# Layer-norm inverse standard deviation: epsilon and scaling folded into the variance reductions, the whole root iteration moved to GpSimd with a new polynomial, and the semaphores and DVE schedule around it

A Trainium2 kernel in raw Bass, reviewed for correctness before it was run.

## The reference

~~~python
import numpy as np
import jax
import jax.numpy as jnp
def _softmax(x, axis=-1):
    return jax.nn.softmax(x, axis=axis)
def _gelu(x):
    return jax.nn.gelu(x, approximate=True)
def _silu(x):
    return jax.nn.silu(x)
def _sigmoid(x):
    return jax.nn.sigmoid(x)
def _layernorm(x, axis=-1, eps=1e-05):
    m = jnp.mean(x, axis=axis, keepdims=True)
    v = jnp.var(x, axis=axis, keepdims=True)
    return (x - m) / jnp.sqrt(v + eps)
def _scatter_add(tgt, idx, src, axis=0):
    return tgt.at[idx].add(src)
def _segment_sum(src, seg, n):
    return jax.ops.segment_sum(src, seg, n)
kernel_name = 'mk_vit_tower_d1_tok_img768_r4_055f72'
def setup_inputs(seed: int=0):
    np.random.seed(seed)
    _w = jnp.asarray
    def _rec_inputs():
        import jax
        import jax.numpy as jnp
        _rk = jax.random.key(seed)
        x = -0.000147625 + 0.999875 * jax.random.normal(jax.random.fold_in(_rk, 1), (64, 12, 224, 224), jnp.float32)
        return x
    x = _rec_inputs()
    def _L0_tok_setup():
        import jax, jax.numpy as jnp
        import numpy as np
        IMG = 224
        PATCH = 16
        EMBED = 192
        C = 12
        B = 64
        key = jax.random.key(seed)
        k1, k2 = jax.random.split(key)
        x = jax.random.normal(k1, (B, C, IMG, IMG), dtype=jnp.float32)
        channel_weights = jax.random.normal(k2, (C, EMBED), dtype=jnp.float32)
        return {'x': x, 'channel_weights': channel_weights}
    _L0_tok_all = _L0_tok_setup()
    _L0_tok_in = {k: v for k, v in _L0_tok_all.items() if k in ('channel_weights',)}
    del _L0_tok_all
    def _L0_attn_setup():
        import math
        import jax, jax.numpy as jnp
        import numpy as np
        B, N, D_IN, D_OUT = (8, 512, 192, 192)
        key = jax.random.key(seed)
        k1, k2, k3 = jax.random.split(key, 3)
        x = jax.random.normal(k1, (B, N, D_IN), dtype=jnp.float32)
        W_qkv = jax.random.normal(k2, (D_IN, 3 * D_OUT), dtype=jnp.float32) * (1.0 / math.sqrt(D_IN))
        b_qkv = jax.random.normal(k3, (3 * D_OUT,), dtype=jnp.float32) * 0.02
        return {'x': x, 'W_qkv': W_qkv, 'b_qkv': b_qkv}
    _L0_attn_all = _L0_attn_setup()
    _L0_attn_in = {k: v for k, v in _L0_attn_all.items() if k in ('W_qkv', 'b_qkv')}
    del _L0_attn_all
    def _L0_ffn_setup():
        import math
        import jax, jax.numpy as jnp
        import numpy as np
        EMBED_CHOICES = [96, 144, 192]
        RATIO_CHOICES = [2, 3, 4]
        E_MAX = 192
        H_MAX = 768
        def new_gelu(x):
            c = math.sqrt(2.0 / math.pi)
            return 0.5 * x * (1.0 + jnp.tanh(c * (x + 0.044715 * x * x * x)))
        def _mixed_coeffs(alpha_e, alpha_r):
            h_idx = jnp.arange(H_MAX)
            d_idx = jnp.arange(E_MAX)
            C0 = jnp.zeros((H_MAX, E_MAX), jnp.float32)
            c0b = jnp.zeros((H_MAX,), jnp.float32)
            C1 = jnp.zeros((E_MAX, H_MAX), jnp.float32)
            c1b = jnp.zeros((E_MAX,), jnp.float32)
            for i, e in enumerate(EMBED_CHOICES):
                m_in = (d_idx < e).astype(jnp.float32)
                for j, r in enumerate(RATIO_CHOICES):
                    a = alpha_e[i] * alpha_r[j]
                    m_out = (h_idx < r * e).astype(jnp.float32)
                    C0 = C0 + a * (m_out[:, None] * m_in[None, :])
                    c0b = c0b + a * m_out
                    C1 = C1 + a * (m_in[:, None] * m_out[None, :])
                    c1b = c1b + a * m_in
            return (C0, c0b, C1, c1b)
        key = jax.random.key(seed)
        ks = jax.random.split(key, 6)
        x = jax.random.normal(ks[0], (8, 512, E_MAX), jnp.float32)
        w_fc = jax.random.normal(ks[1], (H_MAX, E_MAX), jnp.float32) * 0.02
        b_fc = jnp.zeros((H_MAX,), jnp.float32)
        w_proj = jax.random.normal(ks[2], (E_MAX, H_MAX), jnp.float32) * 0.02
        b_proj = jnp.zeros((E_MAX,), jnp.float32)
        alpha_e = jax.nn.softmax(jax.random.normal(ks[3], (3,), jnp.float32))
        alpha_r = jax.nn.softmax(jax.random.normal(ks[4], (3,), jnp.float32))
        return {'x': x, 'w_fc': w_fc, 'b_fc': b_fc, 'w_proj': w_proj, 'b_proj': b_proj, 'alpha_e': alpha_e, 'alpha_r': alpha_r}
    _L0_ffn_all = _L0_ffn_setup()
    _L0_ffn_in = {k: v for k, v in _L0_ffn_all.items() if k in ('w_fc', 'b_fc', 'w_proj', 'b_proj', 'alpha_e', 'alpha_r')}
    del _L0_ffn_all
    return {'x': x, 'L0_tok_channel_weights': _L0_tok_in['channel_weights'], 'L0_attn_W_qkv': _L0_attn_in['W_qkv'], 'L0_attn_b_qkv': _L0_attn_in['b_qkv'], 'L0_ffn_w_fc': _L0_ffn_in['w_fc'], 'L0_ffn_b_fc': _L0_ffn_in['b_fc'], 'L0_ffn_w_proj': _L0_ffn_in['w_proj'], 'L0_ffn_b_proj': _L0_ffn_in['b_proj'], 'L0_ffn_alpha_e': _L0_ffn_in['alpha_e'], 'L0_ffn_alpha_r': _L0_ffn_in['alpha_r']}
def reference(x, L0_tok_channel_weights, L0_attn_W_qkv, L0_attn_b_qkv, L0_ffn_w_fc, L0_ffn_b_fc, L0_ffn_w_proj, L0_ffn_b_proj, L0_ffn_alpha_e, L0_ffn_alpha_r):
    import jax
    import jax.numpy as jnp
    def _L0_tok_ref(x, channel_weights):
        import jax, jax.numpy as jnp
        import numpy as np
        IMG = 224
        PATCH = 16
        EMBED = 192
        C = 12
        B = 64
        Bb, Cc, H, W = x.shape
        K = PATCH
        n = H // K
        pooled = x.reshape(Bb, Cc, n, K, n, K).sum(axis=(3, 5))
        out = jnp.einsum('bcij,ce->bije', pooled, channel_weights)
        return out.reshape(Bb, n * n, EMBED)
    def _L0_attn_ref(x, W_qkv, b_qkv):
        import math
        import jax, jax.numpy as jnp
        import numpy as np
        B, N, D_IN, D_OUT = (8, 512, 192, 192)
        d_out = D_OUT
        qkv = jnp.einsum('bnd,de->bne', x, W_qkv) + b_qkv
        q = qkv[:, :, :d_out]
        k = qkv[:, :, d_out:2 * d_out]
        v = qkv[:, :, 2 * d_out:3 * d_out]
        scale = 1.0 / math.sqrt(d_out)
        scores = jnp.einsum('bqd,bkd->bqk', q, k) * scale
        attn = jax.nn.softmax(scores, axis=-1)
        context = jnp.einsum('bqk,bkd->bqd', attn, v)
        return context
    def _L0_ffn_ref(x, w_fc, b_fc, w_proj, b_proj, alpha_e, alpha_r):
        import math
        import jax, jax.numpy as jnp
        import numpy as np
        EMBED_CHOICES = [96, 144, 192]
        RATIO_CHOICES = [2, 3, 4]
        E_MAX = 192
        H_MAX = 768
        def new_gelu(x):
            c = math.sqrt(2.0 / math.pi)
            return 0.5 * x * (1.0 + jnp.tanh(c * (x + 0.044715 * x * x * x)))
        def _mixed_coeffs(alpha_e, alpha_r):
            h_idx = jnp.arange(H_MAX)
            d_idx = jnp.arange(E_MAX)
            C0 = jnp.zeros((H_MAX, E_MAX), jnp.float32)
            c0b = jnp.zeros((H_MAX,), jnp.float32)
            C1 = jnp.zeros((E_MAX, H_MAX), jnp.float32)
            c1b = jnp.zeros((E_MAX,), jnp.float32)
            for i, e in enumerate(EMBED_CHOICES):
                m_in = (d_idx < e).astype(jnp.float32)
                for j, r in enumerate(RATIO_CHOICES):
                    a = alpha_e[i] * alpha_r[j]
                    m_out = (h_idx < r * e).astype(jnp.float32)
                    C0 = C0 + a * (m_out[:, None] * m_in[None, :])
                    c0b = c0b + a * m_out
                    C1 = C1 + a * (m_in[:, None] * m_out[None, :])
                    c1b = c1b + a * m_in
            return (C0, c0b, C1, c1b)
        C0, c0b, C1, c1b = _mixed_coeffs(alpha_e, alpha_r)
        W0 = w_fc * C0
        b0 = b_fc * c0b
        h = jnp.einsum('bte,he->bth', x, W0) + b0
        h = new_gelu(h)
        W1 = w_proj * C1
        b1 = b_proj * c1b
        out = jnp.einsum('bth,eh->bte', h, W1) + b1
        return out
    h = _L0_tok_ref(x, L0_tok_channel_weights)
    h = h + _L0_attn_ref(_layernorm(h, axis=-1), L0_attn_W_qkv, L0_attn_b_qkv)
    h = h + _L0_ffn_ref(_layernorm(h, axis=-1), L0_ffn_w_fc, L0_ffn_b_fc, L0_ffn_w_proj, L0_ffn_b_proj, L0_ffn_alpha_e, L0_ffn_alpha_r)
    return h
_drawn_inputs = setup_inputs
def setup_inputs(seed=0):
    import zlib
    import numpy as np
    out = dict(_drawn_inputs(seed))
    spreads = {'L0_ffn_b_fc': (0.0, 0.8), 'L0_ffn_b_proj': (0.0, 2.0)}
    factors = {'L0_attn_W_qkv': 8.0,
     'L0_attn_b_qkv': 31.481,
     'L0_ffn_w_fc': 8.0,
     'L0_ffn_w_proj': 8.0,
     'L0_ffn_alpha_e': 8.0,
     'L0_ffn_alpha_r': 8.0}
    for name, (base, spread) in spreads.items():
        noise = np.random.default_rng([zlib.crc32(name.encode()), seed]).standard_normal(out[name].shape)
        drawn = base * np.exp(spread * noise) if base else spread * noise
        out[name] = jnp.asarray(drawn.astype(out[name].dtype))
    for name, factor in factors.items():
        out[name] = (out[name] * factor).astype(out[name].dtype)
    return out
~~~

## The kernel before

This version passed the check below.

Parts that the change does not touch are left out, as marked.

~~~python
from contextlib import ExitStack
import numpy as np
import concourse.bass as bass
from concourse import mybir
F32 = mybir.dt.float32
F32R = mybir.dt.float32r
I32 = mybir.dt.int32
ALU = mybir.AluOpType
ACT = mybir.ActivationFunctionType
AX = mybir.AxisListType
IMAGES, CHANNELS, SIDE = 64, 12, 224
PATCH = 16
GRID = SIDE // PATCH
TOKENS = GRID * GRID
EMBED = 192
HIDDEN = 768
EPS = 1e-5
EMBED_CHOICES = (96, 144, 192)
RATIO_CHOICES = (2, 3, 4)
MIXES = len(EMBED_CHOICES) * len(RATIO_CHOICES)
GROUP = 4
GROUPS = IMAGES // GROUP
Q = 32
HALF = TOKENS // 2
PLANES = 16
TILES = GROUP * CHANNELS // PLANES
RUNS, RUN = 4, PATCH // 4
HALF_GRID = GRID // 2
PIECES = ((0, 2), (2, 4), (4, 6), (6, 7))
E2 = EMBED // 2
HT = HIDDEN // 128
PAIR_TOKENS = 2 * TOKENS
GROUP_TOKENS = GROUP * TOKENS
OUT_TILES = 7
TILE_TOKENS = GROUP_TOKENS // OUT_TILES
TILES_A = 4
COLS_A, COLS_B = TILES_A * TILE_TOKENS, (OUT_TILES - TILES_A) * TILE_TOKENS
PAIRS = (OUT_TILES + 1) // 2
CHUNKS = OUT_TILES * HIDDEN // 128
ONE_P = CHANNELS
CTX = CHANNELS
ONE_U = 2 * CHANNELS
BASIS = ONE_U + 1
ONE_F = BASIS
MAX_P = Q - 1
COLS = GROUP * CHANNELS
SEL_AT = 128
MASK_G = SEL_AT + TILES * 2 * COLS
MASK_S = MASK_G + 128
ONE_B, LO_W = MASK_S + 128, MASK_S + 256
FULL = LO_W + 1
ROW_P, ROW_C, ROW_ONE_U, ROW_ONE_P, ROW_ONE_F, ROW_IN = 0, 128, 256, 384, 512, 640
ROW_OUT = ROW_IN + EMBED
ROW_48 = ROW_OUT + HIDDEN
ROWS = ROW_48 + COLS
PAIR_MASK = TILES * 2 * 128
PAIRED = PAIR_MASK + COLS
SLOTS = len(PIECES) * TILES
LAG = 4
MAGIC = float(0x5F3759DF)
STEPS = 72
SEND_SLOTS = (47, 50)
PE_ORDER = {
    "loop": {
        "sum_rows": (54, 73), "turn_phat": 100, "apply_a": 103, "scores": 106, "turn_max": 112, "scores_t": 115,
        "weigh": 122, "turn_context": 130, "turn_u": 134, "apply_g2": 138, "turn_u_four": 160, "turn_uhat": 183,
        "hidden": (191, 195, 199, 203, 208, 218, 225, 227, 234, 237, 243, 246),
        "project": (228, 229, 230, 231, 233, 235, 236, 238, 239, 240, 241, 242, 245, 248, 249, 251, 252, 253, 254,
            257, 258, 260, 261, 262, 264, 265, 268, 269, 272, 273, 276, 277, 279, 281, 288, 291, 292, 293, 294, 295,
# ... lines 70 to 72 left out
ACT_ORDER = {
# ... lines 74 to 78 left out
}
POOL_ORDER = {
    "inverse_roots": 3,
    "loop": {
        "scale_p": 76, "scale_u": 151, "p_into_u": 82, "split_u": 144,
        "low_part": (157, 158, 159, 160, 217, 218, 221, 222, 224, 225, 227, 228),
    },
}
DVE_ORDER = {
    "statistics": 3,
    "loop": {
        "reduce": (0, 4, 5, 6, 7, 8, 11, 12, 13, 14, 15, 17), "maxima": (81, 82), "context": 88, "norm1": 73,
        "norm2": 146,
    },
}
PE_SETUP = {"basis": (0, 0), "coef": (0, 1), "gram": (0, 2), "w1": (0, 71), "w0t": (0, 71), "resid": (1, 31),
            "f": ((1, 34), (1, 43), (1, 43), (1, 58), (1, 58), (1, 62))}
ACT_SETUP = {"coef": (0, 0), "basis": (0, 1), "w1": (1, 8), "w0t": (1, 8), "f": (1, 25)}
DVE_SETUP = {"gram": (0, 0), "scores": (0, 8), "basis": (0, 8), "g2": (0, 14),
             "biases": (0, 17), "resid": (1, 11), "f": (1, 18)}
POOL_SETUP = {"wproj": (0, 0), "w1": (1, 10), "w0t": (1, 10)}
def constants():
    full = np.zeros((128, FULL), np.float32)
    full[:, :128] = np.eye(128)
    plane, half = np.arange(128) // (2 * RUNS), np.arange(128) // RUNS % 2
    for t in range(TILES):
        for p in range(128):
            full[p, SEL_AT + COLS * (2 * t + half[p]) + PLANES * t + plane[p]] = 1.0
    block = np.kron(np.eye(GROUP), np.ones((Q, Q)))
    full[:, MASK_G:MASK_G + 128] = block / EMBED
    full[:, MASK_S:MASK_S + 128] = block / np.sqrt(EMBED)
    for b in range(GROUP):
        full[Q * b + ONE_P, ONE_B + Q * b + MAX_P] = 1.0
    quadrant = np.arange(128) // Q
    full[:, LO_W] = -(quadrant // 2)
    rows = np.zeros((CHANNELS, ROWS), np.float32)
    for b in range(GROUP):
        for c in range(CHANNELS):
            rows[c, ROW_P + Q * b + c] = 1.0
            rows[c, ROW_C + Q * b + CTX + c] = 1.0
            rows[c, ROW_48 + CHANNELS * b + c] = 1.0
        rows[0, ROW_ONE_U + Q * b + ONE_U] = 1.0
        rows[0, ROW_ONE_P + Q * b + ONE_P] = 1.0
        rows[0, ROW_ONE_F + Q * b + ONE_F] = 1.0
    for i, e in enumerate(EMBED_CHOICES):
        for j, r in enumerate(RATIO_CHOICES):
            k = len(RATIO_CHOICES) * i + j
            rows[k, ROW_IN:ROW_IN + e] = 1.0
            rows[k, ROW_OUT:ROW_OUT + r * e] = 1.0
    paired = np.zeros((COLS, PAIRED), np.float32)
    for t in range(TILES):
        for p in range(128):
            paired[PLANES * t + plane[p], 128 * (2 * t + half[p]) + p] = 1.0
    paired[:, PAIR_MASK:] = np.kron(np.eye(GROUP), np.ones((CHANNELS, CHANNELS))) / EMBED
    return full, rows, paired
def build(nc, x, cw, wqkv, bqkv, wfc, bfc, wproj, bproj, alpha_e, alpha_r, const_full, const_rows, const_paired, out):
    with ExitStack() as ctx:
        def sb(name, shape, dt=F32):
            return ctx.enter_context(nc.sbuf_tensor(name, shape, dt))
        def sem(name):
            return ctx.enter_context(nc.semaphore(name))
        cf = sb("cf", [128, FULL])
        cr = sb("cr", [CHANNELS, ROWS])
        cw_sb = sb("cw_sb", [CHANNELS, EMBED])
        cw_mean = sb("cw_mean", [CHANNELS, 1])
        cwc = sb("cwc", [CHANNELS, EMBED])
        wqkv_sb = sb("wqkv_sb", [E2, 2, 3 * EMBED])
        bqkv_sb = sb("bqkv_sb", [1, 3 * EMBED])
# ... lines 147 to 157 left out
        score_mat = sb("score_mat", [128, 128])
        g2 = sb("g2", [128, 128])
        resid_hi = sb("resid_hi", [128, EMBED], F32R)
        resid_stack = sb("resid_stack", [128, EMBED], F32R)
# ... lines 162 to 164 left out
        xs = sb("xs", [128, TILES, HALF_GRID, RUN * SIDE])
        pooled = [sb("pooled0", [128, TILES, HALF]), sb("pooled1", [128, TILES, HALF])]
        p_tok = sb("p_tok", [HALF, 2, GROUP, CHANNELS])
        context_rows = sb("context_rows", [128, TOKENS])
        u_tok = sb("u_tok", [HALF, 2, GROUP, Q])
        phat_tok = sb("phat_tok", [HALF, 2, GROUP, Q])
        u_four = sb("u_four", [HALF, 2, GROUP, 4, Q])
        uhat_tok = sb("uhat_tok", [HALF, 2, GROUP, BASIS])
        uhat_four = sb("uhat_four", [HALF, 2, GROUP, 4, Q])
        prod = sb("prod", [HALF, 2, 2, GROUP, BASIS])
        stat = sb("stat", [HALF, 4, 2, 2 * GROUP])
        newton = sb("newton", [HALF, 2, 2 * GROUP])
        phat_rows = sb("phat_rows", [128, TOKENS])
        b_rows = sb("b_rows", [128, TOKENS])
        probs_t = sb("probs_t", [HALF, GROUP, 2, TOKENS])
        three_halves = sb("three_halves", [HALF, 2, 2 * GROUP])
        zero = sb("zero", [128, 1])
        row_inv = sb("row_inv", [HALF, 2, GROUP])
        warmed = sb("warmed", [128, 2 * GROUPS])
        u_rows = sb("u_rows", [128, TOKENS])
        u_stack = [sb("u_stack0", [128, GROUP_TOKENS], F32R), sb("u_stack1", [128, GROUP_TOKENS], F32R)]
        uhat_stack = sb("uhat_stack", [128, GROUP_TOKENS], F32R)
        h_f32 = sb("h_f32", [128, 4, COLS_A])
        h_hi = sb("h_hi", [128, HT, GROUP_TOKENS], F32R)
        h_lo = sb("h_lo", [128, HT, GROUP_TOKENS], F32R)
        out_sb = sb("out_sb", [128, 2, OUT_TILES, EMBED])
        coef = probs_t[0:E2].rearrange("p b h k -> p (b h k)")[:, 0:2 * HIDDEN].rearrange("p (k h) -> p k h", k=2)
        w0t = h_f32[0:E2].rearrange("p s c -> p (s c)")[:, 0:2 * HIDDEN].rearrange("p (k h) -> p k h", k=2)
        cwt = prod[0:E2].rearrange("p n h b r -> p (n h b r)")[:, 0:256].rearrange("p (k c) -> p k c", k=2)
        wfc_sb = out_sb[:, 0, 0:HT, :]
        paired_sb = h_f32[0:COLS].rearrange("p s c -> p (s c)")[:, 0:PAIRED]
# ... lines 196 to 200 left out
        ps = ctx.enter_context(nc.psum_tensor("ps", [128, 8, 512], F32))
        HB, OB = 4, 6
# ... lines 203 to 213 left out
        setup_pool = sem("setup_pool")
        setup_pool_self = sem("setup_pool_self")
        scored = sem("scored")
        reduced = sem("reduced")
        pool_summed = sem("pool_summed")
        p_tok_ready = sem("p_tok_ready")
        norm1_multiplied = sem("norm1_multiplied")
        norm1_summed = sem("norm1_summed")
        norm2_multiplied = sem("norm2_multiplied")
        norm2_summed = sem("norm2_summed")
        stat_steps = sem("stat_steps")
        newton_steps = sem("newton_steps")
        phat_tok_ready = sem("phat_tok_ready")
        phat_turned = sem("phat_turned")
        phat_rows_ready = sem("phat_rows_ready")
        b_summed = sem("b_summed")
        b_rows_ready = sem("b_rows_ready")
        scores_ready = sem("scores_ready")
        max_ready = sem("max_ready")
        max_turned = sem("max_turned")
        max_rows_ready = sem("max_rows_ready")
# ... lines 235 to 276 left out
        POOL_WPROJ, POOL_W0T, POOL_W1 = range(1, 4)
        block = ctx.enter_context(nc.Block())
        def first(n):
            return is_step(n, 0)
        def order(table, m):
# ... lines 282 to 284 left out
        def run(iteration):
            for n in range(GROUPS + LAG):
                iteration(n, {k for k in range(LAG + 1) if 0 <= n - k < GROUPS})
        @block.sync
        def _(sp):
            def load(n, slot):
# ... lines 291 to 297 left out
            def send(m, part):
                sp.wait_ge(out_taken, PAIRS * m + 2 * part + 2)
                tiles = (slice(0, TILES_A), slice(TILES_A, OUT_TILES))[part]
                sp.dma_start(out_tiles[m, columns[part]].rearrange("(m t) e -> m t e", m=TILE_TOKENS),
                             out_sb[0:TILE_TOKENS, m % 2, tiles]).then_inc(out_sent[m % 2], 16)
            def iteration(n, on, loads=True):
                for slot in range(SLOTS):
                    if loads:
                        reload(n + 1, slot)
                    for part in range(2):
                        k, at = divmod(SEND_SLOTS[part], SLOTS)
                        if slot == at and k in on:
                            send(n - k, part)
            sp.dma_start(cw_sb[:], cw).then_inc(cw_landed, 16)
# ... lines 312 to 330 left out
            for half in range(2):
                sp.wait_ge(out_sent[half], 16 * GROUPS)
        @block.vector
        def _(dve):
            def reduce_piece(n, slot):
                t, piece = divmod(slot, len(PIECES))
                low, high = PIECES[piece]
                dve.wait_ge(x_landed[slot], 16 * (high - low) * n + 16 * (high - low))
                if piece == 0 and n >= 2:
                    dve.wait_ge(pool_summed, 2 * n - 2)
                rows = xs[:, t, low:high, :].rearrange("p i (r j k) -> p i j r k", r=RUN, k=PATCH)
                dve.tensor_reduce(pooled[n % 2][:, t, GRID * low:GRID * high].rearrange("p (i j) -> p i j", j=GRID), rows,
                                  AX.XY, ALU.add).then_inc(reduced, 1)
            def norm1(m):
                if first(m):
                    dve.wait_ge(setup_pool_self, 10)
                dve.wait_ge(p_tok_ready, m + 1)
                gram = ps[0:HALF, 0, 0:4 * COLS].rearrange("p (h g b r) -> p h g b r", h=2, g=2, b=GROUP)
                dve.tensor_tensor(prod[:, 0, :, :, 0:CHANNELS], p_tok[:], gram[:, :, 1],
                                  ALU.mult).then_inc(norm1_multiplied, 1)
                dve.wait_ge(norm1_multiplied, m + 1)
                dve.tensor_reduce(stat[:, 0, 0, :], prod[:, 0, :, :, 0:CHANNELS].rearrange("p h b r -> p (h b) r"),
                                  AX.X, ALU.add).then_inc(norm1_summed, 1)
            def norm2(m):
                dve.wait_ge(g2_summed, m + 1)
                gram2 = ps[0:HALF, 1, 0:256].rearrange("p (h b r) -> p h b r", h=2, b=GROUP)
                dve.tensor_tensor(prod[:, 1], u_tok[:, :, :, 0:BASIS], gram2[:, :, :, 0:BASIS],
                                  ALU.mult).then_inc(norm2_multiplied, 1)
                dve.wait_ge(norm2_multiplied, m + 1)
                dve.tensor_reduce(stat[:, 0, 1, :], prod[:, 1].rearrange("p h b r -> p (h b) r"),
                                  AX.X, ALU.add).then_inc(norm2_summed, 1)
            def statistics(n, on):
                if 1 in on:
                    dve.wait_ge(norm1_summed, n)
                if 2 in on:
                    dve.wait_ge(norm2_summed, n - 1)
                dve.tensor_scalar(stat[:, 1], stat[:, 0], EPS, None, ALU.add).then_inc(stat_steps, 1)
                dve.wait_ge(stat_steps, 2 * n - 1)
                dve.tensor_scalar(stat[:, 3], stat[:, 1], -0.5, None, ALU.mult)
                dve.tensor_scalar(stat[:, 2].bitcast(I32), stat[:, 1].bitcast(I32), -0.5, MAGIC,
                                  ALU.mult, ALU.add).then_inc(stat_steps, 1)
            def maxima(m, pair):
                b = slice(2 * pair, 2 * pair + 2)
                dve.wait_ge(scores_ready, 4 * m + 2 * pair + 2)
                dve.tensor_reduce(phat_tok[:, :, b, MAX_P].rearrange("p h b -> p b h"),
                                  ps[0:HALF, b, 0:PAIR_TOKENS].rearrange("p b (h k) -> p b h k", h=2),
                                  AX.X, ALU.max, negate=True).then_inc(max_ready, 1)
            def context(m):
                dve.wait_ge(context_ready, m + 1)
                if not first(m):
                    dve.wait_ge(uhat_scaled, 2 * m)
                sums = ps[0:HALF, 1, 256:512].rearrange("p (h b r) -> p h b r", h=2, b=GROUP)
                dve.reciprocal(row_inv[:], sums[:, :, :, ONE_P]).then_inc(row_inv_ready, 1)
                dve.wait_ge(row_inv_ready, m + 1)
                dve.tensor_tensor(u_tok[:, :, :, CTX:ONE_U], sums[:, :, :, 0:CHANNELS],
                                  row_inv[:].unsqueeze(3).broadcast_to([HALF, 2, GROUP, CHANNELS]),
                                  ALU.mult).then_inc(u_tok_ready, 1)
            def setup_centre():
                dve.wait_ge(cw_landed, 16)
                dve.tensor_reduce(cw_mean[:], cw_sb[:], AX.X, ALU.add, negate=True).then_inc(setup_dve, 1)
                dve.wait_ge(setup_dve, 1)
                dve.tensor_scalar(cw_mean[:], cw_mean[:], 1.0 / EMBED, None, ALU.mult).then_inc(setup_dve, 1)
                dve.wait_ge(setup_dve, 2)
                dve.tensor_scalar(cwc[:], cw_sb[:], cw_mean[:], None, ALU.add).then_inc(setup_dve, 1)
                dve.wait_ge(mix_landed, 32)
                dve.tensor_tensor(mix[:], alpha_sb[:, 0:1], alpha_sb[:, 1:2], ALU.mult).then_inc(setup_dve, 1)
                dve.wait_ge(setup_dve, 4)
                dve.wait_ge(cr_landed, 16)
                dve.tensor_scalar(mix_in[:], cr[0:MIXES, ROW_IN:ROW_IN + EMBED], mix[:], None,
                                  ALU.mult).then_inc(setup_dve, 1)
            def setup_gram():
                dve.wait_ge(cf_landed, 32)
                dve.tensor_copy(sel_gram[:, :, :, 0, :].rearrange("p t h c -> p (t h) c"),
                                cf[:, SEL_AT:MASK_G].rearrange("p (t c) -> p t c", c=COLS))
                dve.wait_ge(setup_pe, PE_G1)
                dve.tensor_tensor(gram_48[:], ps[0:COLS, 0, 0:COLS], paired_sb[:, PAIR_MASK:],
                                  ALU.mult).then_inc(setup_dve, 1)
            def setup_scores():
                dve.wait_ge(setup_pe, PE_A)
                dve.tensor_tensor(score_mat[:], ps[:, 1, 0:128], cf[:, MASK_S:MASK_S + 128],
                                  ALU.mult).then_inc(scored, 1)
                dve.wait_ge(scored, 1)
                dve.tensor_tensor(score_mat[:], score_mat[:], cf[:, ONE_B:ONE_B + 128], ALU.add).then_inc(setup_dve, 1)
            def setup_basis():
                dve.wait_ge(setup_pe, PE_BASIS)
                dve.tensor_copy(basis_sb, ps[:, 0, 0:EMBED]).then_inc(setup_dve, 1)
                dve.wait_ge(setup_dve, 8)
                dve.tensor_reduce(basis_mean[:], basis_sb, AX.X, ALU.add, negate=True).then_inc(setup_dve, 1)
                dve.wait_ge(setup_dve, 9)
                dve.tensor_scalar(basis_mean[:], basis_mean[:], 1.0 / EMBED, None, ALU.mult).then_inc(setup_dve, 1)
                dve.wait_ge(setup_dve, 10)
                dve.tensor_scalar(basis_c, basis_sb, basis_mean[:], None, ALU.add).then_inc(setup_dve, 1)
            def setup_g2():
                dve.wait_ge(setup_pe, PE_G2)
                dve.tensor_tensor(g2[:], ps[:, 1, 0:128], cf[:, MASK_G:MASK_G + 128], ALU.mult).then_inc(setup_dve, 1)
            def setup_biases():
                dve.wait_ge(setup_pe, PE_MIX)
                dve.wait_ge(wfc_landed, 32)
                dve.wait_ge(wproj_landed, 32)
                for k in range(2):
                    dve.tensor_tensor(bfc_sb[0:1, 384 * k:384 * (k + 1)], bfc_sb[0:1, 384 * k:384 * (k + 1)],
                                      ps[0:1, 4 + k, 0:384], ALU.mult)
                dve.tensor_tensor(bproj_sb, bproj_sb, ps[0:1, 6, 0:EMBED], ALU.mult).then_inc(setup_dve, 1)
            def setup_resid():
                dve.wait_ge(setup_pe, PE_RESID)
                dve.tensor_copy(resid_hi[:], ps[:, 7, 0:EMBED]).then_inc(scored, 1)
                dve.wait_ge(scored, 2)
                dve.scalar_tensor_tensor(
                    out=resid_stack[:], in0=resid_hi[:].bitcast(F32), scalar=cf[:, LO_W:LO_W + 1],
                    in1=ps[:, 7, 0:EMBED], op0=ALU.mult, op1=ALU.add).then_inc(setup_dve, 1)
            def setup_f():
                dve.wait_ge(setup_act, ACT_FHI)
                for k in range(2):
                    last = dve.scalar_tensor_tensor(
                        out=f_stack[:, 384 * k:384 * (k + 1)], in0=f_hi[:, 384 * k:384 * (k + 1)].bitcast(F32),
                        scalar=cf[:, LO_W:LO_W + 1], in1=ps[:, 4 + k, 0:384], op0=ALU.mult, op1=ALU.add)
                last.then_inc(setup_dve, 1)
            SETUP = {"gram": setup_gram, "scores": setup_scores, "basis": setup_basis, "g2": setup_g2,
                     "biases": setup_biases, "resid": setup_resid, "f": setup_f}
            def iteration(n, on):
                for step in range(STEPS):
                    for k in sorted(on, reverse=True):
                        m, now = n - k, STEPS * k + step
                        at = order(DVE_ORDER, m)
                        for slot in range(SLOTS):
                            if now == at["reduce"][slot]:
                                reduce_piece(m, slot)
                        for pair in range(2):
                            if now == at["maxima"][pair]:
                                maxima(m, pair)
                        if now == at["context"]:
                            context(m)
                        if now == at["norm1"]:
                            norm1(m)
                        if now == at["norm2"]:
                            norm2(m)
                    if step == DVE_ORDER["statistics"] and (1 in on or 2 in on):
                        statistics(n, on)
                    for piece, build_piece in SETUP.items():
                        if is_step(n, DVE_SETUP[piece][0]) and step == DVE_SETUP[piece][1]:
                            build_piece()
            setup_centre()
            run(iteration)
        @block.tensor
        def _(pe):
            def mm(o, a, b, start=True, stop=True):
                return pe.matmul(o, a, b, start=start, stop=stop)
# ... lines 478 to 593 left out
            def apply_a(m):
                pe.wait_ge(phat_rows_ready, m + 1)
                mm(ps[:, 0, 0:TOKENS], score_mat[:], phat_rows[:]).then_inc(b_summed, 1)
            def scores(m):
                pe.wait_ge(b_rows_ready, m + 1)
                if not first(m):
# ... lines 600 to 698 left out
            SETUP = {"basis": setup_basis, "coef": setup_coef, "gram": setup_gram, "w0t": setup_w0t, "w1": setup_w1, "resid": setup_resid}
            def iteration(n, on):
                for step in range(STEPS):
                    for k in sorted(on, reverse=True):
                        m, now = n - k, STEPS * k + step
                        at = order(PE_ORDER, m)
                        if now == at["sum_rows"][0]:
# ... lines 706 to 710 left out
                        if now == at["apply_a"]:
                            apply_a(m)
                        if now == at["scores"]:
                            scores(m)
                        if now == at["turn_max"]:
                            turn_max(m)
# ... lines 717 to 736 left out
                    for piece, build_piece in SETUP.items():
                        if is_step(n, PE_SETUP[piece][0]) and step == PE_SETUP[piece][1]:
                            build_piece()
                    for part in range(6):
                        if is_step(n, PE_SETUP["f"][part][0]) and step == PE_SETUP["f"][part][1]:
                            setup_f(part)
            setup()
            run(iteration)
        @block.scalar
        def _(act):
            def setup():
                act.wait_ge(setup_pool_self, 10)
                act.wait_ge(setup_pe, PE_CWT)
                act.copy(cwt_48[:], ps[0:E2, 2, 0:2 * COLS].rearrange("p (k c) -> p k c", k=2))
                act.copy(cwt, ps[0:E2, 0, 0:256].rearrange("p (k c) -> p k c", k=2))
                act.copy(cwt_ctx[:], ps[0:E2, 0, 256:512].rearrange("p (k c) -> p k c", k=2)).then_inc(setup_act, 1)
                act.wait_ge(setup_pe, PE_ROWS)
                act.copy(sel_gram[:, :, :, 1, :].rearrange("p t h c -> p (t h) c"),
                         ps[:, 1, 0:2 * TILES * COLS].rearrange("p (t c) -> p t c", c=COLS)).then_inc(setup_act, 1)
                act.wait_ge(setup_pe, PE_QKT)
                act.copy(qkt[:], ps[0:E2, 3, :].rearrange("p (j c) -> p j c", j=4)).then_inc(setup_act, 1)
# ... lines 758 to 778 left out
            def copy_p_tok(m):
                act.wait_ge(pool_summed, 2 * m + 2)
                if not first(m):
                    act.wait_ge(p_in_u_ready, m)
                sums = ps[0:HALF, 0, 0:4 * COLS].rearrange("p (h g c) -> p h g c", h=2, g=2)
# ... lines 784 to 793 left out
            def exponentials(m):
                if first(m):
                    act.wait_ge(setup_pool, POOL_W0T)
                for b in range(GROUP):
# ... lines 798 to 836 left out
            def take_out(f, pair):
                tiles = slice(2 * pair, min(2 * pair + 2, OUT_TILES))
                act.wait_ge(out_summed, OUT_TILES * f + tiles.stop)
                if pair == 0 and f >= 2:
                    act.wait_ge(out_sent[f % 2], 32 * (f // 2))
                summed = ps[0:TILE_TOKENS, OB + pair % 2, :].rearrange("p (t c) -> p t c", t=2)
                act.copy(out_sb[0:TILE_TOKENS, f % 2, tiles, :],
                         summed[:, 0:tiles.stop - tiles.start, 0:EMBED]).then_inc(out_taken, 1)
            SETUP = {"coef": setup_coef, "basis": setup_basis, "w0t": setup_w0t, "w1": setup_w1, "f": setup_f}
            def iteration(n, on):
                for step in range(STEPS):
                    for k in sorted(on, reverse=True):
                        m, now = n - k, STEPS * k + step
                        at = order(ACT_ORDER, m)
                        if now == at["copy_p_tok"]:
# ... lines 852 to 878 left out
                    for piece, build_piece in SETUP.items():
                        if is_step(n, ACT_SETUP[piece][0]) and step == ACT_SETUP[piece][1]:
                            build_piece()
            setup()
            run(iteration)
        @block.gpsimd
        def _(pool):
            def halves(a):
                return a[:].rearrange("p h b c r -> p (h b) c r")
            def setup():
                pool.memset(stat[:], 1.0).then_inc(setup_pool_self, 1)
                pool.memset(phat_tok[:], 0.0).then_inc(setup_pool_self, 1)
                pool.memset(u_tok[:], 0.0).then_inc(setup_pool_self, 1)
                pool.memset(uhat_four[:], 0.0).then_inc(setup_pool_self, 1)
                pool.memset(u_four[:], 0.0).then_inc(setup_pool_self, 1)
                pool.wait_ge(setup_pool_self, 5)
                pool.memset(phat_tok[:, :, :, ONE_P:ONE_P + 1], 1.0).then_inc(setup_pool_self, 1)
                pool.memset(u_tok[:, :, :, ONE_U:ONE_U + 1], 1.0).then_inc(setup_pool_self, 1)
                pool.memset(halves(uhat_four)[:, :, 0::2, ONE_F:ONE_F + 1], 1.0).then_inc(setup_pool_self, 1)
                pool.memset(zero[:], 0.0).then_inc(setup_pool_self, 1)
                pool.memset(three_halves[:], 1.5).then_inc(setup_pool_self, 1)
                pool.wait_ge(setup_pool_self, 10)
            def setup_wproj():
                pool.wait_ge(setup_act, ACT_COEF)
                pool.wait_ge(wproj_landed, 32)
                pool.tensor_tensor(wproj_sb[:], wproj_sb[:], coef, ALU.mult).then_inc(setup_pool, 1)
            def setup_w0t():
                pool.wait_ge(setup_act, ACT_W0T)
                pool.tensor_tensor(w0t, w0t, coef, ALU.mult).then_inc(setup_pool, 1)
            def setup_w1():
                pool.wait_ge(setup_act, ACT_W1)
                pool.tensor_tensor(w1_lo[:], w1_f32, w1_hi[:].bitcast(F32), ALU.subtract).then_inc(setup_pool, 1)
            inv_std = stat[:, 2].rearrange("p k (h b) -> p k h b", h=2)
            def inverse_roots(n):
                at = 12 * (n - 1)
                pool.wait_ge(stat_steps, 2 * n)
                h, y = stat[:, 3], stat[:, 2]
                for step in range(3):
                    pool.tensor_tensor(newton[:], y, y, ALU.mult).then_inc(newton_steps, 1)
                    pool.wait_ge(newton_steps, at + 4 * step + 1)
                    pool.tensor_tensor(newton[:], newton[:], h, ALU.mult).then_inc(newton_steps, 1)
                    pool.wait_ge(newton_steps, at + 4 * step + 2)
                    pool.tensor_tensor(newton[:], newton[:], three_halves[:], ALU.add).then_inc(newton_steps, 1)
                    pool.wait_ge(newton_steps, at + 4 * step + 3)
                    pool.tensor_tensor(y, y, newton[:], ALU.mult).then_inc(newton_steps, 1)
                    pool.wait_ge(newton_steps, at + 4 * step + 4)
            def scale_p(m):
                if not first(m):
                    pool.wait_ge(context_summed, m)
                for h in range(2):
                    pool.tensor_tensor(phat_tok[:, h, :, 0:CHANNELS], p_tok[:, h],
                                       inv_std[:, 0, h, :].unsqueeze(2).broadcast_to([HALF, GROUP, CHANNELS]),
                                       ALU.mult).then_inc(phat_tok_ready, 1)
                pool.memset(phat_tok[:, :, :, MAX_P:MAX_P + 1], 0.0).then_inc(phat_tok_ready, 1)
            def scale_u(m):
                if not first(m):
                    pool.wait_ge(uhat_turned, m)
                for h in range(2):
                    pool.tensor_tensor(uhat_tok[:, h], u_tok[:, h, :, 0:BASIS],
                                       inv_std[:, 1, h, :].unsqueeze(2).broadcast_to([HALF, GROUP, BASIS]),
                                       ALU.mult).then_inc(uhat_scaled, 1)
                for h in range(2):
                    pool.wait_ge(uhat_scaled, 2 * m + h + 1)
                    pool.tensor_tensor(high(uhat_four, h), twice(uhat_tok[:, h]), zeros_four,
                                       ALU.add).then_inc(uhat_hi_ready, 1)
                for h in range(2):
                    pool.wait_ge(uhat_hi_ready, 2 * m + h + 1)
                    pool.tensor_tensor(low(uhat_four, h), twice(uhat_tok[:, h]), high(uhat_four, h).bitcast(F32),
                                       ALU.subtract).then_inc(uhat_four_ready, 1)
            def split_u(m):
                pool.wait_ge(u_tok_ready, m + 1)
                pool.wait_ge(p_in_u_ready, m + 1)
                if not first(m):
                    pool.wait_ge(u_four_turned, m)
                for h in range(2):
                    pool.tensor_tensor(high(u_four, h), twice(u_tok[:, h, :, 0:BASIS]), zeros_four,
                                       ALU.add).then_inc(u_hi_ready, 1)
                for h in range(2):
                    pool.wait_ge(u_hi_ready, 2 * m + h + 1)
                    pool.tensor_tensor(low(u_four, h), twice(u_tok[:, h, :, 0:BASIS]),
                                       high(u_four, h).bitcast(F32), ALU.subtract).then_inc(u_four_ready, 1)
            def low_part(f, unit):
                part, t = divmod(unit, HT)
                pool.wait_ge(gelu_done, 12 * f + unit + 1)
                pool.tensor_tensor(h_lo[:, t, columns[part]], h_f32[:, unit % 4, 0:width[part]],
                                   h_hi[:, t, columns[part]].bitcast(F32), ALU.subtract).then_inc(h_lo_ready, 1)
            zeros_four = zero[0:HALF, :].unsqueeze(2).unsqueeze(3).broadcast_to([HALF, GROUP, 2, BASIS])
            def twice(a):
                return a.unsqueeze(2).broadcast_to([HALF, GROUP, 2, BASIS])
            def high(a, h):
                return a[:, h, :, 0::2, 0:BASIS].bitcast(F32R)
            def low(a, h):
                return a[:, h, :, 1::2, 0:BASIS]
            def p_columns(a):
                return a[:, :, :, 0:CHANNELS].rearrange("p h b r -> p (h b) r")
            zeros = zero[0:HALF, :].unsqueeze(2).broadcast_to([HALF, 2 * GROUP, CHANNELS])
            def p_into_u(m):
                if not first(m):
                    pool.wait_ge(uhat_scaled, 2 * m)
                pool.tensor_tensor(p_columns(u_tok), p_tok[:].rearrange("p h b r -> p (h b) r"), zeros,
                                   ALU.add).then_inc(p_in_u_ready, 1)
            SETUP = {"wproj": setup_wproj, "w0t": setup_w0t, "w1": setup_w1}
            def iteration(n, on):
                for step in range(STEPS):
                    if step == POOL_ORDER["inverse_roots"] and (1 in on or 2 in on):
                        inverse_roots(n)
                    for k in sorted(on, reverse=True):
                        m, now = n - k, STEPS * k + step
                        at = order(POOL_ORDER, m)
                        if now == at["scale_p"]:
                            scale_p(m)
                        if now == at["scale_u"]:
                            scale_u(m)
                        if now == at["p_into_u"]:
                            p_into_u(m)
# ... lines 994 to 998 left out
                    for piece, build_piece in SETUP.items():
                        if is_step(n, POOL_SETUP[piece][0]) and step == POOL_SETUP[piece][1]:
                            build_piece()
            setup()
            run(iteration)
def kernel(x, L0_tok_channel_weights, L0_attn_W_qkv, L0_attn_b_qkv, L0_ffn_w_fc, L0_ffn_b_fc, L0_ffn_w_proj,
           L0_ffn_b_proj, L0_ffn_alpha_e, L0_ffn_alpha_r):
    import concourse.bacc as bacc
    from concourse.bass_utils import run_bass_kernel_spmd
    full, rows, paired = constants()
    arrays = {
        "x": x, "cw": L0_tok_channel_weights, "wqkv": L0_attn_W_qkv, "bqkv": L0_attn_b_qkv.reshape(1, -1),
        "wfc": L0_ffn_w_fc, "bfc": L0_ffn_b_fc.reshape(1, -1), "wproj": L0_ffn_w_proj,
        "bproj": L0_ffn_b_proj.reshape(1, -1),
        "alpha_e": np.repeat(L0_ffn_alpha_e, len(RATIO_CHOICES)).reshape(-1, 1),
        "alpha_r": np.tile(L0_ffn_alpha_r, len(EMBED_CHOICES)).reshape(-1, 1),
        "const_full": full, "const_rows": rows, "const_paired": paired,
    }
    arrays = {k: np.ascontiguousarray(v) for k, v in arrays.items()}
    nc = bacc.Bacc("TRN2", target_bir_lowering=False, num_devices=1)
    args = [nc.dram_tensor(k, v.shape, F32, kind="ExternalInput").ap() for k, v in arrays.items()]
    out = nc.dram_tensor("out", (IMAGES, TOKENS, EMBED), F32, kind="ExternalOutput").ap()
# ... lines 1021 to 1024 left out
~~~

## The change

The change removes the DVE `statistics` step. A constant column in `prod` now adds epsilon inside the norm reductions, and the Gram masks carry a factor `VAR`, so `stat[:, 0]` holds `VAR * (variance + eps)` directly. GpSimd forms the seed with a shifted magic constant that yields a negative root. It then runs one Newton step and one third-order step whose constant factors cancel by the choice of `VAR`. That gives 11 GpSimd operations per iteration, counted by one semaphore `root_steps`, with less DVE work and smaller buffers.

~~~diff
--- before.py
+++ after.py
@@ -56,9 +56,13 @@
 PAIR_MASK = TILES * 2 * 128
 PAIRED = PAIR_MASK + COLS
 SLOTS = len(PIECES) * TILES
 LAG = 4
-MAGIC = float(0x5F3759DF)
+VAR = (3.0 / 256.0) ** (1.0 / 7.0)
+SECOND = 3.0 * VAR
+THIRD, THIRD_REST = 40.0 * VAR ** 3 / 3.0, 80.0 * VAR ** 6
+ROOT_OPS = 11
+MAGIC = float(0x5F3759DF + int(np.log2(VAR) * 2 ** 22) - 2 ** 31)
 STEPS = 72
 SEND_SLOTS = (47, 50)
 PE_ORDER = {
     "loop": {
@@ -84,19 +88,18 @@
         "low_part": (157, 158, 159, 160, 217, 218, 221, 222, 224, 225, 227, 228),
     },
 }
 DVE_ORDER = {
-    "statistics": 3,
     "loop": {
-        "reduce": (0, 4, 5, 6, 7, 8, 11, 12, 13, 14, 15, 17), "maxima": (81, 82), "context": 88, "norm1": 73,
+        "reduce": (0, 3, 4, 5, 6, 7, 10, 11, 12, 13, 14, 16), "maxima": (80, 81), "context": 87, "norm1": 73,
         "norm2": 146,
     },
 }
 PE_SETUP = {"basis": (0, 0), "coef": (0, 1), "gram": (0, 2), "w1": (0, 71), "w0t": (0, 71), "resid": (1, 31),
             "f": ((1, 34), (1, 43), (1, 43), (1, 58), (1, 58), (1, 62))}
 ACT_SETUP = {"coef": (0, 0), "basis": (0, 1), "w1": (1, 8), "w0t": (1, 8), "f": (1, 25)}
-DVE_SETUP = {"gram": (0, 0), "scores": (0, 8), "basis": (0, 8), "g2": (0, 14),
-             "biases": (0, 17), "resid": (1, 11), "f": (1, 18)}
+DVE_SETUP = {"gram": (0, 0), "scores": (0, 7), "basis": (0, 7), "g2": (0, 13),
+             "biases": (0, 16), "resid": (1, 10), "f": (1, 17)}
 POOL_SETUP = {"wproj": (0, 0), "w1": (1, 10), "w0t": (1, 10)}
 def constants():
     full = np.zeros((128, FULL), np.float32)
     full[:, :128] = np.eye(128)
@@ -104,9 +107,9 @@
     for t in range(TILES):
         for p in range(128):
             full[p, SEL_AT + COLS * (2 * t + half[p]) + PLANES * t + plane[p]] = 1.0
     block = np.kron(np.eye(GROUP), np.ones((Q, Q)))
-    full[:, MASK_G:MASK_G + 128] = block / EMBED
+    full[:, MASK_G:MASK_G + 128] = block * (VAR / EMBED)
     full[:, MASK_S:MASK_S + 128] = block / np.sqrt(EMBED)
     for b in range(GROUP):
         full[Q * b + ONE_P, ONE_B + Q * b + MAX_P] = 1.0
     quadrant = np.arange(128) // Q
@@ -128,9 +131,9 @@
     paired = np.zeros((COLS, PAIRED), np.float32)
     for t in range(TILES):
         for p in range(128):
             paired[PLANES * t + plane[p], 128 * (2 * t + half[p]) + p] = 1.0
-    paired[:, PAIR_MASK:] = np.kron(np.eye(GROUP), np.ones((CHANNELS, CHANNELS))) / EMBED
+    paired[:, PAIR_MASK:] = np.kron(np.eye(GROUP), np.ones((CHANNELS, CHANNELS))) * (VAR / EMBED)
     return full, rows, paired
 def build(nc, x, cw, wqkv, bqkv, wfc, bfc, wproj, bproj, alpha_e, alpha_r, const_full, const_rows, const_paired, out):
     with ExitStack() as ctx:
         def sb(name, shape, dt=F32):
@@ -170,15 +173,14 @@
         phat_tok = sb("phat_tok", [HALF, 2, GROUP, Q])
         u_four = sb("u_four", [HALF, 2, GROUP, 4, Q])
         uhat_tok = sb("uhat_tok", [HALF, 2, GROUP, BASIS])
         uhat_four = sb("uhat_four", [HALF, 2, GROUP, 4, Q])
-        prod = sb("prod", [HALF, 2, 2, GROUP, BASIS])
-        stat = sb("stat", [HALF, 4, 2, 2 * GROUP])
+        prod = sb("prod", [HALF, 2, 2, GROUP, BASIS + 1])
+        stat = sb("stat", [HALF, 2, 2, 2 * GROUP])
         newton = sb("newton", [HALF, 2, 2 * GROUP])
         phat_rows = sb("phat_rows", [128, TOKENS])
         b_rows = sb("b_rows", [128, TOKENS])
         probs_t = sb("probs_t", [HALF, GROUP, 2, TOKENS])
-        three_halves = sb("three_halves", [HALF, 2, 2 * GROUP])
         zero = sb("zero", [128, 1])
         row_inv = sb("row_inv", [HALF, 2, GROUP])
         warmed = sb("warmed", [128, 2 * GROUPS])
         u_rows = sb("u_rows", [128, TOKENS])
@@ -220,10 +222,9 @@
         norm1_multiplied = sem("norm1_multiplied")
         norm1_summed = sem("norm1_summed")
         norm2_multiplied = sem("norm2_multiplied")
         norm2_summed = sem("norm2_summed")
-        stat_steps = sem("stat_steps")
-        newton_steps = sem("newton_steps")
+        root_steps = sem("root_steps")
         phat_tok_ready = sem("phat_tok_ready")
         phat_turned = sem("phat_turned")
         phat_rows_ready = sem("phat_rows_ready")
         b_summed = sem("b_summed")
@@ -342,34 +343,29 @@
                 dve.tensor_reduce(pooled[n % 2][:, t, GRID * low:GRID * high].rearrange("p (i j) -> p i j", j=GRID), rows,
                                   AX.XY, ALU.add).then_inc(reduced, 1)
             def norm1(m):
                 if first(m):
-                    dve.wait_ge(setup_pool_self, 10)
+                    dve.wait_ge(setup_pool_self, 9)
+                    dve.memset(prod[:, 0, :, :, CHANNELS], VAR * EPS)
+                    dve.memset(prod[:, 1, :, :, BASIS], VAR * EPS)
                 dve.wait_ge(p_tok_ready, m + 1)
                 gram = ps[0:HALF, 0, 0:4 * COLS].rearrange("p (h g b r) -> p h g b r", h=2, g=2, b=GROUP)
                 dve.tensor_tensor(prod[:, 0, :, :, 0:CHANNELS], p_tok[:], gram[:, :, 1],
                                   ALU.mult).then_inc(norm1_multiplied, 1)
                 dve.wait_ge(norm1_multiplied, m + 1)
-                dve.tensor_reduce(stat[:, 0, 0, :], prod[:, 0, :, :, 0:CHANNELS].rearrange("p h b r -> p (h b) r"),
+                if not first(m):
+                    dve.wait_ge(root_steps, ROOT_OPS * m)
+                dve.tensor_reduce(stat[:, 0, 0, :], prod[:, 0, :, :, 0:CHANNELS + 1].rearrange("p h b r -> p (h b) r"),
                                   AX.X, ALU.add).then_inc(norm1_summed, 1)
             def norm2(m):
                 dve.wait_ge(g2_summed, m + 1)
                 gram2 = ps[0:HALF, 1, 0:256].rearrange("p (h b r) -> p h b r", h=2, b=GROUP)
-                dve.tensor_tensor(prod[:, 1], u_tok[:, :, :, 0:BASIS], gram2[:, :, :, 0:BASIS],
+                dve.tensor_tensor(prod[:, 1, :, :, 0:BASIS], u_tok[:, :, :, 0:BASIS], gram2[:, :, :, 0:BASIS],
                                   ALU.mult).then_inc(norm2_multiplied, 1)
                 dve.wait_ge(norm2_multiplied, m + 1)
+                dve.wait_ge(root_steps, ROOT_OPS * (m + 1))
                 dve.tensor_reduce(stat[:, 0, 1, :], prod[:, 1].rearrange("p h b r -> p (h b) r"),
                                   AX.X, ALU.add).then_inc(norm2_summed, 1)
-            def statistics(n, on):
-                if 1 in on:
-                    dve.wait_ge(norm1_summed, n)
-                if 2 in on:
-                    dve.wait_ge(norm2_summed, n - 1)
-                dve.tensor_scalar(stat[:, 1], stat[:, 0], EPS, None, ALU.add).then_inc(stat_steps, 1)
-                dve.wait_ge(stat_steps, 2 * n - 1)
-                dve.tensor_scalar(stat[:, 3], stat[:, 1], -0.5, None, ALU.mult)
-                dve.tensor_scalar(stat[:, 2].bitcast(I32), stat[:, 1].bitcast(I32), -0.5, MAGIC,
-                                  ALU.mult, ALU.add).then_inc(stat_steps, 1)
             def maxima(m, pair):
                 b = slice(2 * pair, 2 * pair + 2)
                 dve.wait_ge(scores_ready, 4 * m + 2 * pair + 2)
                 dve.tensor_reduce(phat_tok[:, :, b, MAX_P].rearrange("p h b -> p b h"),
@@ -463,10 +459,8 @@
                         if now == at["norm1"]:
                             norm1(m)
                         if now == at["norm2"]:
                             norm2(m)
-                    if step == DVE_ORDER["statistics"] and (1 in on or 2 in on):
-                        statistics(n, on)
                     for piece, build_piece in SETUP.items():
                         if is_step(n, DVE_SETUP[piece][0]) and step == DVE_SETUP[piece][1]:
                             build_piece()
             setup_centre()
@@ -744,9 +738,9 @@
             run(iteration)
         @block.scalar
         def _(act):
             def setup():
-                act.wait_ge(setup_pool_self, 10)
+                act.wait_ge(setup_pool_self, 9)
                 act.wait_ge(setup_pe, PE_CWT)
                 act.copy(cwt_48[:], ps[0:E2, 2, 0:2 * COLS].rearrange("p (k c) -> p k c", k=2))
                 act.copy(cwt, ps[0:E2, 0, 0:256].rearrange("p (k c) -> p k c", k=2))
                 act.copy(cwt_ctx[:], ps[0:E2, 0, 256:512].rearrange("p (k c) -> p k c", k=2)).then_inc(setup_act, 1)
@@ -895,10 +889,9 @@
                 pool.memset(phat_tok[:, :, :, ONE_P:ONE_P + 1], 1.0).then_inc(setup_pool_self, 1)
                 pool.memset(u_tok[:, :, :, ONE_U:ONE_U + 1], 1.0).then_inc(setup_pool_self, 1)
                 pool.memset(halves(uhat_four)[:, :, 0::2, ONE_F:ONE_F + 1], 1.0).then_inc(setup_pool_self, 1)
                 pool.memset(zero[:], 0.0).then_inc(setup_pool_self, 1)
-                pool.memset(three_halves[:], 1.5).then_inc(setup_pool_self, 1)
-                pool.wait_ge(setup_pool_self, 10)
+                pool.wait_ge(setup_pool_self, 9)
             def setup_wproj():
                 pool.wait_ge(setup_act, ACT_COEF)
                 pool.wait_ge(wproj_landed, 32)
                 pool.tensor_tensor(wproj_sb[:], wproj_sb[:], coef, ALU.mult).then_inc(setup_pool, 1)
@@ -907,22 +900,39 @@
                 pool.tensor_tensor(w0t, w0t, coef, ALU.mult).then_inc(setup_pool, 1)
             def setup_w1():
                 pool.wait_ge(setup_act, ACT_W1)
                 pool.tensor_tensor(w1_lo[:], w1_f32, w1_hi[:].bitcast(F32), ALU.subtract).then_inc(setup_pool, 1)
-            inv_std = stat[:, 2].rearrange("p k (h b) -> p k h b", h=2)
-            def inverse_roots(n):
-                at = 12 * (n - 1)
-                pool.wait_ge(stat_steps, 2 * n)
-                h, y = stat[:, 3], stat[:, 2]
-                for step in range(3):
-                    pool.tensor_tensor(newton[:], y, y, ALU.mult).then_inc(newton_steps, 1)
-                    pool.wait_ge(newton_steps, at + 4 * step + 1)
-                    pool.tensor_tensor(newton[:], newton[:], h, ALU.mult).then_inc(newton_steps, 1)
-                    pool.wait_ge(newton_steps, at + 4 * step + 2)
-                    pool.tensor_tensor(newton[:], newton[:], three_halves[:], ALU.add).then_inc(newton_steps, 1)
-                    pool.wait_ge(newton_steps, at + 4 * step + 3)
-                    pool.tensor_tensor(y, y, newton[:], ALU.mult).then_inc(newton_steps, 1)
-                    pool.wait_ge(newton_steps, at + 4 * step + 4)
+            inv_std = stat[:, 1].rearrange("p k (h b) -> p k h b", h=2)
+            def inverse_roots(n, on):
+                at = ROOT_OPS * (n - 1)
+                if 1 in on:
+                    pool.wait_ge(norm1_summed, n)
+                if 2 in on:
+                    pool.wait_ge(norm2_summed, n - 1)
+                var, y = stat[:, 0], stat[:, 1]
+                pool.tensor_scalar(y.bitcast(I32), var.bitcast(I32), -0.5, MAGIC,
+                                   ALU.mult, ALU.add).then_inc(root_steps, 1)
+                pool.wait_ge(root_steps, at + 1)
+                pool.tensor_tensor(newton[:], y, y, ALU.mult).then_inc(root_steps, 1)
+                pool.wait_ge(root_steps, at + 2)
+                pool.tensor_tensor(newton[:], newton[:], var, ALU.mult).then_inc(root_steps, 1)
+                pool.wait_ge(root_steps, at + 3)
+                pool.tensor_scalar(newton[:], newton[:], SECOND, None, ALU.subtract).then_inc(root_steps, 1)
+                pool.wait_ge(root_steps, at + 4)
+                pool.tensor_tensor(y, newton[:], y, ALU.mult).then_inc(root_steps, 1)
+                pool.wait_ge(root_steps, at + 5)
+                pool.tensor_tensor(newton[:], y, y, ALU.mult).then_inc(root_steps, 1)
+                pool.wait_ge(root_steps, at + 6)
+                pool.tensor_tensor(newton[:], newton[:], var, ALU.mult).then_inc(root_steps, 1)
+                pool.wait_ge(root_steps, at + 7)
+                pool.tensor_scalar(newton[:], newton[:], THIRD / 2.0, None, ALU.subtract).then_inc(root_steps, 1)
+                pool.wait_ge(root_steps, at + 8)
+                pool.tensor_tensor(newton[:], newton[:], newton[:], ALU.mult).then_inc(root_steps, 1)
+                pool.wait_ge(root_steps, at + 9)
+                pool.tensor_scalar(newton[:], newton[:], THIRD_REST - THIRD ** 2 / 4.0, None, ALU.add).then_inc(root_steps, 1)
+                pool.wait_ge(root_steps, at + 10)
+                pool.tensor_tensor(y, newton[:], y, ALU.mult).then_inc(root_steps, 1)
+                pool.wait_ge(root_steps, at + 11)
             def scale_p(m):
                 if not first(m):
                     pool.wait_ge(context_summed, m)
                 for h in range(2):
@@ -980,9 +990,9 @@
             SETUP = {"wproj": setup_wproj, "w0t": setup_w0t, "w1": setup_w1}
             def iteration(n, on):
                 for step in range(STEPS):
                     if step == POOL_ORDER["inverse_roots"] and (1 in on or 2 in on):
-                        inverse_roots(n)
+                        inverse_roots(n, on)
                     for k in sorted(on, reverse=True):
                         m, now = n - k, STEPS * k + step
                         at = order(POOL_ORDER, m)
                         if now == at["scale_p"]:
~~~

## The check

The check is the build for the chip, then a run in the instruction-level simulator with its race detector on. The run must end, and the outputs must be finite and agree with the reference within bounds. The ways it can end:

A. it passes
B. a data race: two accesses to the same memory (SBUF, PSUM or DRAM) that nothing orders, a PSUM bank conflict among them
C. a semaphore race: a wait that different increments can meet, or an increment or clear that is not ordered with a wait and can change what the wait sees
D. deadlock or hang: instructions wait on each other for ever, whether the build finds the cycle, the simulator stops, or the run times out
E. NaN or inf turns up in an output or on the way
F. wrong values: finite, but they differ from the reference by more than the check allows
G. a read of memory that was never written or still holds another tile's data, or an access out of bounds
H. the build refuses the kernel: no space, an operand or instruction that the hardware rules do not allow, or a check of the builder such as low-precision accumulation
I. the chip stops the program with an error

## The review, before the run

**Algebra.** Write v for variance plus epsilon, so `var` = VAR·v, with VAR = (3/256)^(1/7) ≈ 0.530.
- The seed is `-0.5 * bits + MAGIC`, with MAGIC ≈ -5.54e8. For `var` = 1 the int32 is about -1.0865e9, whose bits read about -0.737. The target is -sqrt(VAR) = -0.728. For variances in the thousands the sum is about -1.13e9, still inside int32.
- `newton - SECOND` is VAR(r-3). Times the negative y it gives 2·VAR times a Newton iterate, now positive.
- The second round gives 16·VAR^6·(r² - 10r/3 + 5). The product is (256/3)·VAR^7 = 1 times the third-order update (15-10r+3r²)/8.
- Even a 4.6% seed error falls to about 3e-3, then about 1e-7. No step cancels badly.

**Epsilon and scale.** Both masks, `MASK_G` and `PAIR_MASK`, carry `VAR / EMBED`, and the column holds `VAR * EPS`. norm1 reduces 13 columns and norm2 reduces 26. Each reads only columns that the products or the memsets wrote.

**`stat[:, 0]`, DVE writes and GpSimd reads.**
- `inverse_roots(n)` runs for n = 1..17 and starts at 11(n-1).
- It waits for `norm1_summed` ≥ n and `norm2_summed` ≥ n-1, each only where that stage is live.
- norm1(m) waits for 11m, which is the end of `inverse_roots(m)`. norm2(m) waits for 11(m+1). The last is norm2(15) at 176, reached by n = 16.
- GpSimd cannot run past a pending DVE wait, since the next roots need the sum behind that wait. At n = 1 the unused half holds the memset 1.0.

**`stat[:, 1]`, rewritten by GpSimd after `scale_p` and `scale_u` read it.**
- `norm2_summed` ≥ n-1 implies norm2(n-2), which follows scale_p(n-2) through scores, context and g2.
- context(n-2) waited for `uhat_scaled` ≥ 2(n-2), so scale_u(n-3) is done.
- Every step inside the root has its own wait.

**`prod` reuse without the old DVE self-waits.**
- norm1(m+1) needs p_tok(m+1), whose copy waits for `p_in_u_ready` ≥ m+1. That increment follows `inverse_roots(m+1)` on GpSimd, which waited for norm1(m)'s reduction.
- norm2(m+1) is ordered through context(m+1) and scale_u(m).

**`prod` aliases `cwt`; least trusted on ordering.** The two new memsets come before `dve.wait_ge(p_tok_ready, m + 1)`, and they overlap the first 256 words that hold `cwt`. DVE reaches them at (1,1), after waits on PE_G1, PE_A, PE_BASIS, PE_G2 and PE_MIX. Of the PE setups placed before (1,1), only `w1` and `w0t` at (0,71) fall outside those waits. They feed weight transposes and should not need `cwt`. The enlarged `prod` has 416 words, so the view still fits.

**Memset to reduction on DVE.** The memset has no increment of its own. The multiply after it increments `norm1_multiplied`, and the reduction waits on that. The old kernel relied on the same pattern, for example two bias multiplies with only a later increment.

**Setup count.** Dropping `three_halves` leaves nine memsets, and all three visible waits now say 9. A leftover wait for 10 in unseen code would hang, but none of the shown users keeps it.

**Deadlock.** The new DVE wait on the previous roots is mostly implied already by context's `uhat_scaled` wait. For m = 1 it needs only norm1(0). DVE slots after step 3 all shift by one, which keeps their relative order.

**Space.** `stat` shrinks by 32 words per partition, `three_halves` goes, and `prod` grows by 16 words.

**Build; least trusted overall.** `tensor_scalar` on int32 views now runs on GpSimd, where the visible kernel used only `tensor_tensor` and memset. The Trainium skill's GPSIMD reference says its ordinary elementwise path computes in fp32 and limits exact integer arithmetic to an all-integer `TENSOR_TENSOR` add. The seed should therefore match the DVE one within rounding. No PSUM operand is involved.

Chances: A 82, B 5, C 1, D 3, E 1, F 4, G 1, H 3, I 0.

Forecast: A

## The result

The version passed the check. It also gave the right result on a Trainium2 chip.

## Which parts matter

Each of these was run through the same check:

- the change without its part at lines 346 to 352 (from `dve.wait_ge(setup_pool_self, 10)`) of the kernel before: deadlocked ("DeadlockException: Deadlock detected! / simulate(): machine quiescent with 49 timeline(s) still parked — deadlock: /   core 0 I-122: parked on SemWait { wait: SyncWait { sync_type: semaphore, id: 125, ant_name: Some("reduced"), wait_mode: sem_ge_imm, wait_value: Some(14), wait_reg: None }, receive_overhead_ns: 0 }")

## Why

**Setup count.** This is the one place a run decides. The GpSimd `setup` still increments `setup_pool_self` five times for the zero and one fills. Four more follow for the three constant columns and `zero`, so the semaphore stops at nine. The removed `three_halves` memset was the tenth.

With lines 346 to 352 left in their old form, `norm1` keeps `dve.wait_ge(setup_pool_self, 10)`, which no trip can meet. On the DVE, iteration 1 runs in this order:
- Step 0 reduces slot 0 of group 1, which brings `reduced` to 12 + 1 = 13.
- Step 1 calls `norm1(0)`, since 73 = 72 + 1, and stops there.
- The reduction of slot 1, the 14th increment, stands later, at step 3.

The printed waiter wants `reduced` at 14. It waits for the DVE, and the DVE waits for a tenth memset that no longer exists. The instruction's engine cannot be told from what is printed.

**`stat[:, 0]`.** `inverse_roots(n)` runs for n = 1 to 17 and leaves `root_steps` at 11n.
- `norm1(m)` runs in iteration m + 1, before the roots of that iteration. It waits for `ROOT_OPS * m`, the previous roots.
- `norm2(m)` runs in iteration m + 2 at step 2. It waits for `ROOT_OPS * (m + 1)`, again the previous roots.
- The roots then wait with `pool.wait_ge(norm1_summed, n)` and `pool.wait_ge(norm2_summed, n - 1)`.

A wait for `ROOT_OPS * (m + 2)` in `norm2` would ask for roots that themselves wait for that reduction, and would hang (not run). Omitting the waits would leave the order to indirect chains (not run).

**`stat[:, 1]`.** Before the roots overwrite it, `scale_p` and `scale_u` must have read it. The chain through `norm2_summed` and context's `uhat_scaled` wait gives that order, though some of its PE links are in lines that are not printed. Each of the eleven root operations also has its own wait.

**`prod`.** The constant columns survive because the multiplies write only `0:CHANNELS` and `0:BASIS`, while the reductions take one column more. Each product is overwritten only after its reduction:
- `p_into_u(m)` follows `inverse_roots(m + 1)` on GpSimd, and the next `copy_p_tok` waits for it.
- For `norm2`, `context(m + 1)` waits for `scale_u(m)`, which follows `inverse_roots(m + 2)`.

The memsets have no increment, but the multiply after them does, and the reduction waits on that.

**Numbers.** With var = VAR·v, the seed is near -1/sqrt(v). `newton - SECOND` is VAR(r - 3), so the second y is near +2·VAR/sqrt(v). The last factor is 16·VAR^6·(r² - 10r/3 + 5), where r is now the new ratio. At r = 1 the product carries 256/3·VAR^7, which is exactly one by the definition of `VAR`. The epsilon column and both masks carry the same `VAR`. A mask left at 1 / EMBED would make the root of that norm wrong (not run).

**Not settled.** The left-out run stops at the count, so it says nothing on whether the memsets, the thirteenth column or the `root_steps` wait is needed by itself. The memsets overlap `cwt`. The passing run shows no race, but the PE lines that read `cwt` are not printed, so the exact ordering line cannot be quoted.

## On a chip

The version also gave the right result on a Trainium2 chip, so the fp32-computed integer seed on GpSimd worked there for these inputs. The simulator pass alone left open how a chip treats the memsets that carry no semaphore. The Trainium skill's VectorE page says the pipeline drain does not make a same-engine read-after-write safe, and that one intervening DVE operation or a semaphore removed the stale reads it measured; here the multiply and its wait stand between.

## The review in hindsight

The forecast was right. The step that mattered most was the setup count: "Dropping `three_halves` leaves nine memsets, and all three visible waits now say 9. A leftover wait for 10 in unseen code would hang". The left-out run shows exactly that hang, with the old wait in `norm1`.

The `root_steps` counts also hold when recounted: 11m for `norm1`, 11(m + 1) for `norm2`, and a last `norm2` wait of 176 met at n = 16. The polynomial work cancels to 256/3·VAR^7 as stated.

One step was weaker. On `cwt` the review closed the suspicion with "They feed weight transposes and should not need `cwt`", which is an expectation and not a line of code. It did label that place as least trusted on ordering, and those PE lines are not printed, so the code shown could not have closed it.

## What to carry to other kernels

When a change removes one producer from a setup counter, recount the increments and find every wait on that semaphore, on every engine; one wait left at the old total stops the kernel, as the left-out run shows. The tool may name a waiter far downstream on another semaphore: take the value it asks for, count how far that semaphore really got, and look at what the producing engine reaches next in program order.
